# A change to a kernel

A Trainium2 kernel in Tile for eight cores. Each change is traced through the code before it is run; then its result is given, and at the end why.

## The inputs

From the reference program:

~~~python
kernel_name = 'mk_conv_preact_d4_conv_nchw256_r4_baff97'
~~~

The reference program's inputs, by name, type and shape, before any split over the cores:

~~~text
x: bfloat16 [32, 64, 28, 28]
L0_conv_fc1_w: bfloat16 [16, 64]
L0_conv_fc2_w: bfloat16 [256, 16]
L0_conv_fc2_b: bfloat16 [256]
L0_conv_weight: bfloat16 [4, 64, 64, 3, 3]
L1_conv_weight: bfloat16 [64, 64, 3, 3]
L1_conv_w_scale: bfloat16 [4]
L1_conv_ps_scale_p: bfloat16 [4]
L1_conv_ps_scale_n: bfloat16 [4]
L3_conv_w_proj: bfloat16 [192, 64]
L3_conv_b_proj: bfloat16 [192]
L3_conv_gn_w: bfloat16 [64]
L3_conv_gn_b: bfloat16 [64]
L3_conv_w_out: bfloat16 [64, 64]
L3_conv_b_out: bfloat16 [64]
~~~

## The kernel

This version passes the check below.

~~~python
import numpy as np
import ml_dtypes
import concourse.bass as bass
from concourse import mybir
from contextlib import ExitStack
F32 = mybir.dt.float32
BF = mybir.dt.bfloat16
FH = mybir.dt.float16
ALU = mybir.AluOpType
ACT = mybir.ActivationFunctionType
AX = mybir.AxisListType
NS = 4
HN = 392
MAGIC = 1536.0
ALPHA = 37.0 / 64.0
BETA = 56.0
AUG = BETA / (16 * ALPHA)
SUM_LO, SUM_HI = 1e-30, 1e34
def input_shard_spec():
    return {"x": (("core_a", "core_b", "hbm"), None, None, None)}
def _dct_const():
    n = 28
    v = np.arange(n)[:, None].astype(np.float64)
    j = np.arange(n)[None, :].astype(np.float64)
    f = np.cos(np.pi * (0.5 + j) * v / n) / np.sqrt(n) * np.where(v != 0, np.sqrt(2.0), 1.0)
    m = np.einsum("kh,vw->hwkv", f, f).reshape(784, 784)
    return np.ascontiguousarray(m.reshape(8, 98, 784).transpose(1, 0, 2)).astype(np.float16)
def _pack():
    p = np.arange(128)
    g = (p % 64) // 2
    parts = [("gm", (g[:, None] == g[None, :]) * 0.25, False), ("gmn", (g[:, None] == g[None, :]) * -0.25, False)]
    dgm = np.zeros((128, 64))
    dgm[p, p % 64] = np.where(p < 64, 1.0, -1.0)
    parts.append(("dgm", dgm, False))
    lo = (p % 32 < 16).astype(np.float64)
    cols = np.stack([np.where(p < 64, 1.0, -1.0), lo * 2 - 1, -ALPHA * (1 - lo), (p % 32 == 16) * 1.0, AUG * (1 - lo), 2 * AUG * (1 - lo), p < 64, p >= 64], 1)
    parts.append(("cols", cols, False))
    parts.append(("ident", np.eye(128), True))
    pm = np.zeros((128, 4, 128))
    for hf in range(2):
        for c in range(64):
            for t in range(2):
                pm[64 * hf + c, 2 * hf + t, 32 * (c // 16) + 16 * t + c % 16] = 1.0
    parts.append(("perm", pm.reshape(128, 512), True))
    parts.append(("id64", np.abs(dgm), True))
    vm = np.zeros((128, 4, 17))
    for h in range(4):
        vm[32 * h : 32 * h + 16, h] = 1.0
    parts.append(("vmask", vm.reshape(128, 68), True))
    off, where, blocks = 0, {}, []
    for name, a, is_bf in parts:
        if is_bf:
            w = np.ascontiguousarray(a.astype(ml_dtypes.bfloat16)).view(np.float32)
        else:
            w = a.astype(np.float32)
        where[name] = (off, w.shape[1], is_bf)
        blocks.append(w)
        off += w.shape[1]
    return np.ascontiguousarray(np.concatenate(blocks, 1)), where
def kernel(tc, ins, outs):
    nc = tc.nc
    out = outs[0]
    ins = {k: v[tuple(slice(None) for _ in v.shape)] for k, v in ins.items()}
    x = ins["x"]
    V, S, G, PE = nc.vector, nc.scalar, nc.gpsimd, nc.tensor
    pack_np, where = _pack()
    d_pack = nc.inline_tensor(pack_np, name="c_pack")
    d_dct = nc.inline_tensor(_dct_const(), name="c_dct")
    with ExitStack() as es:
        cp = es.enter_context(tc.tile_pool(name="cp", bufs=1))
        wp = es.enter_context(tc.tile_pool(name="wp", bufs=2))
        pp = es.enter_context(tc.tile_pool(name="pp", bufs=4))
        psS = es.enter_context(tc.tile_pool(name="psS", bufs=1, space=bass.MemoryType.PSUM))
        psP = es.enter_context(tc.tile_pool(name="psP", bufs=4, space=bass.MemoryType.PSUM))
        psO = es.enter_context(tc.tile_pool(name="psO", bufs=1, space=bass.MemoryType.PSUM))
        def ct(name, shape, dt=F32):
            return cp.tile(shape, dt, name=name)
        def pst(shape, dt=F32):
            return psP.tile(shape, dt, tag="pre", name="pre")
        xH = ct("xH", [128, NS, HN], BF)
        xD = ct("xD", [128, NS, 784], BF)
        xv = x.rearrange("s c h w -> c s (h w)")
        def ld_h(eng, a, b):
            if b == a + 1:
                eng.dma_start(out=xH[:, a], in_=xv[:, a].rearrange("c (f n) -> f c n", f=2))
            else:
                for f in range(2):
                    eng.dma_start(out=xH[64 * f : 64 * f + 64, a:b], in_=xv[:, a:b, f * HN : f * HN + HN])
        def ld_d(eng, a, b):
            if b == a + 1:
                eng.dma_start(out=xD[:, a], in_=xv[:, a].unsqueeze(0).to_broadcast([2, 64, 784]))
            else:
                for f in range(2):
                    eng.dma_start(out=xD[64 * f : 64 * f + 64, a:b], in_=xv[:, a:b])
        pack = ct("pack", [128, pack_np.shape[1]])
        w0n = ct("w0n", [128, 2, 576], BF)
        fc1n = ct("fc1n", [16, 2, 64], BF)
        fc2n = ct("fc2n", [128, 2, 16], BF)
        fc2T = ct("fc2T", [17, 256], BF)
        w1n = ct("w1n", [128, 576], BF)
        wn = ct("wn", [96, 2, 2, 64], BF)
        won = ct("won", [64, 2, 64], BF)
        rows = ct("rows", [1, 404], BF)
        dct = ct("dct", [98, 8, 784], FH)
        RO = {"b": (0, 192), "gw": (192, 64), "gb": (256, 64), "bo": (320, 64), "sw": (384, 4), "sp": (388, 4), "sn": (392, 4)}
        ld_h(nc.sync, 0, 1)
        nc.scalar.dma_start(out=pack[:], in_=d_pack[:, :])
        ld_d(nc.sync, 0, 1)
        nc.scalar.dma_start(out=fc1n[:], in_=ins["L0_conv_fc1_w"].unsqueeze(1).to_broadcast([16, 2, 64]))
        nc.sync.dma_start(out=fc2n[:], in_=ins["L0_conv_fc2_w"].rearrange("(k p) j -> p k j", p=128))
        nc.scalar.dma_start(out=w0n[:], in_=ins["L0_conv_weight"].rearrange("(kp k2) o i a b -> (k2 o) kp (i a b)", k2=2))
        nc.sync.dma_start(out=w1n[:], in_=ins["L1_conv_weight"].rearrange("o i a b -> o (i a b)").unsqueeze(0).to_broadcast([2, 64, 576]))
        nc.gpsimd.dma_start(out=fc2T[16:17, :], in_=ins["L0_conv_fc2_b"].unsqueeze(0))
        for nm, key in (("sw", "L1_conv_w_scale"), ("sp", "L1_conv_ps_scale_p"), ("sn", "L1_conv_ps_scale_n"), ("b", "L3_conv_b_proj"), ("gw", "L3_conv_gn_w"), ("gb", "L3_conv_gn_b"), ("bo", "L3_conv_b_out")):
            o, n = RO[nm]
            nc.gpsimd.dma_start(out=rows[:, o : o + n], in_=ins[key].unsqueeze(0))
        ld_h(nc.sync, 1, 2)
        ld_d(nc.sync, 1, 2)
        nc.sync.dma_start(out=dct[:], in_=d_dct[:, :, :])
        for b in range(2):
            nc.sync.dma_start(out=wn[:, b], in_=ins["L3_conv_w_proj"][96 * b : 96 * b + 96].unsqueeze(1).to_broadcast([96, 2, 64]))
        nc.sync.dma_start(out=won[:], in_=ins["L3_conv_w_out"].unsqueeze(1).to_broadcast([64, 2, 64]))
        ld_h(nc.sync, 2, 4)
        ld_d(nc.sync, 2, 4)
        def cview(name):
            o, n, is_bf = where[name]
            v = pack[:, o : o + n]
            return v.bitcast(BF) if is_bf else v
        gm, gmn, dgm, cols, ident, id64 = (cview(n) for n in ("gm", "gmn", "dgm", "cols", "ident", "id64"))
        perm = cview("perm").rearrange("p (k m) -> p k m", k=4)
        vmask = cview("vmask").rearrange("p (h d) -> p h d", h=4)
        sgn, sabs, kaug, vaug, qaug, qaug2 = (cols[:, i : i + 1] for i in range(6))
        k2mask = cols[:, 6:8]
        X0 = [ct(f"X0_{s}", [128, 30, 32], FH) for s in range(2)]
        X1 = [ct(f"X1_{s}", [128, 30, 32], FH) for s in range(2)]
        AG = [ct(f"AG_{s}", [128, 6, 64], FH) for s in range(2)]
        HB = [ct(f"HB_{s}", [17, 1], FH) for s in range(NS)]
        VT = [ct(f"VT_{s}", [128, 32], FH) for s in range(2)]
        kR = [ct(f"kR_{s}", [128, 128], FH) for s in range(NS)]
        kZ = [[ct(f"kZ_{s}_{h}", [128, 784], FH) for h in range(4)] for s in range(2)]
        PB = [ct(f"PB_{s}", [128, 768], BF) for s in range(4)]
        PT = [ct(f"PT_{s}", [128, 400 + 112], BF) for s in range(2)]
        epsv = ct("epsv", [1, 3])
        one1 = ct("one1", [1, 128])
        oneb = ct("oneb", [1, 128], BF)
        mhalf = ct("mhalf", [128, 1])
        magic_c = ct("magic_c", [128, 1])
        G.memset(mhalf[:], -0.5)
        V.memset(epsv[:], 0.0)
        V.memset(epsv[:, 1:2], 1e-5)
        V.memset(one1[:], 1.0)
        V.memset(oneb[:], 1.0)
        V.memset(magic_c[:], MAGIC)
        for s in range(NS):
            V.memset(HB[s][:], 1.0)
        for i in range(2):
            for b in (X0[i], X1[i]):
                V.memset(b[:, :, 0:2], 0.0)
                V.memset(b[:, :, 30:32], 0.0)
            V.memset(X0[i][:, 0:1], 0.0)
            V.memset(X0[i][:, 28:30], 0.0)
            V.memset(X1[i][:, 29:30], 0.0)
            V.memset(AG[i][64:128, 3:6], 0.0)
            V.memset(VT[i][:], 0.0)
            G.memset(PT[i][:, 400:512], 1.0)
        def zero_k():
            for s in range(NS):
                G.memset(kR[s][:].bitcast(F32), 0.0)
            yield
            for i in range(2):
                for h in range(4):
                    G.memset(kZ[i][h][:].bitcast(F32), 0.0)
                    yield
        fc1T = ct("fc1T", [128, 16], FH)
        fc2D = ct("fc2D", [17, 4, 2, 64], BF)
        W1 = ct("W1", [128, 6, 128], BF)
        sw32 = ct("sw32", [128, 12])
        sp32 = ct("sp32", [128, 4])
        sc1 = ct("sc1", [128, 4])
        DG = ct("DG", [128, 4, 64], BF)
        corr = ct("corr", [128, 1])
        WQ = ct("WQ", [128, 3, 4, 32], BF)
        brow = ct("brow", [1, 3, 4, 32], BF)
        bq = ct("bq", [128, 3])
        bq4 = ct("bq4", [128, 1])
        bvb = ct("bvb", [128, 4, 17], FH)
        WoT = ct("WoT", [128, 2, 64], BF)
        OT = [ct(f"OT_{s}", [128, 4, 128], BF) for s in range(2)]
        gwb = ct("gwb", [128, 4])
        def prep0():
            p = pst([128, 16], BF)
            PE.transpose(p[:], fc1n[:].rearrange("j d c -> j (d c)"), ident[0:16, 0:16])
            V.tensor_scalar(fc1T[:], p[:], 0.5, None, ALU.mult)
            p = pst([16, 2, 128], BF)
            for k in range(2):
                PE.transpose(p[:, k], fc2n[:, k], ident[:])
            V.tensor_copy(fc2T[0:16], p[:].rearrange("j k o -> j (k o)"))
            for k in range(4):
                V.tensor_copy(fc2D[:, k], fc2T[:, 64 * k : 64 * k + 64].unsqueeze(1).to_broadcast([17, 2, 64]))
        def prep1():
            p = pst([128, 12])
            PE.matmul(p[:], oneb[:], rows[:, 384:396], start=True, stop=True)
            V.tensor_copy(sw32[:], p[:])
            V.tensor_copy(sp32[0:64], sw32[0:64, 4:8])
            V.tensor_copy(sp32[64:128], sw32[64:128, 8:12])
            thr = ct("thr", [128, 3, 4])
            for i in range(3):
                V.tensor_scalar(thr[:, i], sw32[:, 0:4], 0.5 + i, None, ALU.mult)
            w1s = ct("w1s", [128, 4, 144], BF)
            V.tensor_scalar(w1s[:].rearrange("p g f -> p (g f)"), w1n[:], sgn, None, ALU.mult)
            wc = ct("wc", [128, 3, 4, 144], BF)
            for g in range(4):
                for i in range(3):
                    V.tensor_scalar(wc[:, i, g], w1s[:, g], thr[:, i, g : g + 1], None, ALU.is_ge if i == 1 else ALU.is_gt)
            yield
            V.tensor_tensor(wc[:, 0], wc[:, 0], wc[:, 1], ALU.add)
            wr = ct("wr", [128, 4, 144], BF)
            V.tensor_tensor(wr[:], wc[:, 0], wc[:, 2], ALU.add)
            w1q = ct("w1q", [128, 6, 4, 2, 16], BF)
            G.memset(w1q[:, 3:6, :, 1], 0.0)
            wr5 = wr[:].rearrange("p g (c a b) -> p b g c a", a=3, b=3)
            for t in range(3):
                for b in range(3):
                    V.tensor_copy(w1q[:, (0 if t < 2 else 3) + b, :, t % 2], wr5[:, b, :, :, t])
            yield
            for half in range(2):
                p = pst([128, 3, 128], BF)
                for i in range(3):
                    PE.transpose(p[:, i], w1q[:, 3 * half + i].rearrange("p g t c -> p (g t c)"), ident[:])
                S.copy(W1[:, 3 * half : 3 * half + 3], p[:])
            V.reciprocal(sc1[:], sp32[:])
            V.tensor_tensor(sc1[:], sw32[:, 0:4], sc1[:], ALU.mult)
            for g in range(4):
                V.tensor_scalar(DG[:, g], dgm, sp32[:, g : g + 1], None, ALU.mult)
            spd = ct("spd", [128, 4])
            V.tensor_tensor(spd[:], sw32[:, 8:12], sw32[:, 4:8], ALU.subtract)
            V.tensor_reduce(corr[:], spd[:], AX.X, ALU.add)
            V.tensor_scalar(corr[:], corr[:], MAGIC, None, ALU.mult)
        def prep3():
            p = pst([128, 2, 96], BF)
            for b in range(2):
                PE.transpose(p[:, b], wn[:, b].rearrange("r d c -> r (d c)"), ident[0:96, 0:96])
            V.memset(WQ[:, 1:3, :, 16:32], 0.0)
            pv = p[:].rearrange("p b (hh m d) -> p (b hh) m d", hh=2, m=3)
            V.tensor_copy(WQ[:, :, :, 0:16], pv.rearrange("p h m d -> p m h d"))
            V.tensor_copy(WQ[:, 0, :, 16:32], pv[:, :, 0])
            V.memset(brow[:], 0.0)
            rb = rows[:, 0:192].rearrange("o (h m d) -> o m h d", h=4, m=3)
            V.tensor_copy(brow[:, :, :, 0:16], rb)
            V.tensor_copy(brow[:, 0, :, 16:32], rb[:, 0])
            yield
            pb = pst([128, 6 + 68])
            for m in range(3):
                PE.matmul(pb[:, m : m + 1], brow[:, m].rearrange("o h d -> o (h d)"), oneb[:, 0:1], start=m == 0, stop=False, skip_group_check=True)
            for i, nm in enumerate(("gw", "gb", "bo")):
                o, n = RO[nm]
                PE.matmul(pb[:, 3 + i : 4 + i], dup[:, i], oneb[:, 0:1], start=False, stop=False, skip_group_check=True)
            PE.matmul(pb[:, 6:74], oneb[:], brow[:, 2, :, 0:17].rearrange("o h d -> o h d"), start=False, stop=True, skip_group_check=True)
            V.tensor_copy(bq[:], pb[:, 0:3])
            V.tensor_tensor(bq[:, 1:2], bq[:, 1:2], kaug, ALU.add)
            V.tensor_tensor(bq[:, 2:3], bq[:, 2:3], vaug, ALU.add)
            V.tensor_scalar(bq4[:], bq[:, 0:1], 4.0, qaug, ALU.mult, ALU.add)
            V.tensor_copy(gwb[:, 0:3], pb[:, 3:6])
            V.tensor_scalar(gwb[:, 3:4], pb[:, 5:6], 0.5, None, ALU.mult)
            V.memset(bvb[:], 1.0)
            V.tensor_copy(bvb[:, :, 0:16], pb[:, 6:74].rearrange("p (h d) -> p h d", d=17)[:, :, 0:16])
            p = pst([128, 64], BF)
            PE.transpose(p[:], won[:].rearrange("o d c -> o (d c)"), ident[0:64, 0:64])
            V.memset(WoT[:], 0.0)
            for k in range(2):
                V.tensor_copy(WoT[64 * k : 64 * k + 64, k], p[64 * k : 64 * k + 64])
                V.memset(OT[k][64:128, 3], 0.0)
        dup = ct("dup", [1, 3, 128], BF)
        def prep_dup():
            V.tensor_copy(dup[:].rearrange("o k (d c) -> o k d c", d=2), rows[:, 192:384].rearrange("o (k c) -> o k c", k=3).unsqueeze(2).to_broadcast([1, 3, 2, 64]))
        def stats(xin):
            st = wp.tile([128, 6], F32, name="st", bufs=4)
            V.bn_stats(st[:], xin)
            mv = wp.tile([128, 2], F32, name="mv", bufs=4)
            V.bn_aggr(mv[:], st[:])
            V.scalar_tensor_tensor(mv[:, 1:2], mv[:, 0:1], mv[:, 0:1], mv[:, 1:2], ALU.mult, ALU.add)
            yield
            pg = pst([128, 3])
            PE.matmul(pg[:], one1[:], epsv[:], start=True, stop=False, skip_group_check=True)
            PE.matmul(pg[:, 0:2], gm, mv[:], start=False, stop=False, skip_group_check=True)
            PE.matmul(pg[:, 2:3], gmn, mv[:, 0:1], start=False, stop=True, skip_group_check=True)
            g2 = pg
            var = wp.tile([128, 1], F32, name="var", bufs=4)
            V.tensor_scalar(var[:], g2[:, 0:1], g2[:, 2:3], g2[:, 1:2], ALU.mult, ALU.add)
            r = wp.tile([128, 1], F32, name="r", bufs=4)
            G.tensor_tensor(r[:], var[:], mhalf[:], ALU.pow)
            nm = wp.tile([128, 1], F32, name="nm", bufs=4)
            V.tensor_tensor(nm[:], g2[:, 2:3], r[:], ALU.mult)
            yield
            return r, nm, mv
        x1 = [ct(f"x1_{s}", [128, HN]) for s in range(NS)]
        x2 = [ct(f"x2_{s}", [128, HN]) for s in range(NS)]
        x3 = [ct(f"x3_{s}", [128, HN]) for s in range(NS)]
        y3 = [ct(f"y3_{s}", [128, HN]) for s in range(NS)]
        oH = ct("oH", [128, NS, HN], BF)
        okc = ct("okc", [128, NS])
        def stage0(s):
            X = X0[s % 2]
            r, nm, mv = yield from stats(xH[:, s])
            pl = wp.tile([128, 1], FH, name="pl")
            V.tensor_scalar(pl[:], mv[:, 0:1], r[:, 0:1], nm[:, 0:1], ALU.mult, ALU.add)
            ph = pst([16, 1])
            PE.matmul(ph[:], fc1T[:], pl[:], start=True, stop=True)
            V.tensor_scalar(HB[s][0:16], ph[:], 0.0, None, ALU.max)
            py = pst([128, 4])
            for i in range(4):
                PE.matmul(py[:, i : i + 1], fc2D[:, i].rearrange("j d o -> j (d o)"), HB[s][:], start=i == 0, stop=i == 3, skip_group_check=True)
            mx = wp.tile([128, 1], F32, name="mx")
            V.tensor_reduce(mx[:], py[:], AX.X, ALU.max)
            ey = wp.tile([128, 4], F32, name="ey")
            V.tensor_scalar(ey[:], py[:], mx[:, 0:1], None, ALU.subtract)
            S.activation(ey[:], ey[:], ACT.Exp, scale=0.25)
            xd = xD[:, s].rearrange("p (h w) -> p h w", w=28)
            V.tensor_scalar(X[0:64, 1:29, 2:30], xd[0:64], r[0:64, 0:1], nm[0:64, 0:1], ALU.mult, ALU.add)
            V.tensor_scalar(X[64:128, 0:28, 2:30], xd[64:128], r[64:128, 0:1], nm[64:128, 0:1], ALU.mult, ALU.add)
            yield
            sm = wp.tile([128, 1], F32, name="sm")
            V.tensor_reduce(sm[:], ey[:], AX.X, ALU.add)
            V.reciprocal(sm[:], sm[:])
            dg = wp.tile([128, 2, 64], FH, name="dg")
            eo = wp.tile([128, 2, 2], F32, name="eo")
            V.tensor_tensor(eo[:], ey[:].rearrange("p (a b) -> p a b", b=2), k2mask.unsqueeze(1).to_broadcast([128, 2, 2]), ALU.mult)
            V.tensor_reduce(ey[:, 0:2], eo[:], AX.X, ALU.add)
            for kp in range(2):
                V.tensor_scalar(dg[:, kp], id64, ey[:, kp : kp + 1], sm[:, 0:1], ALU.mult, ALU.mult)
            pa = pst([128, 6, 64])
            w0v = w0n[:].rearrange("p kp (i a) -> p kp i a", a=9)
            for t in range(2):
                for dx in range(3):
                    for kp in range(2):
                        PE.matmul(pa[64 * t : 64 * t + 64, dx], w0v[:, kp, :, 3 * t + dx], dg[:, kp], start=dx == 0 and kp == 0, stop=t == 1 and dx == 2 and kp == 1, skip_group_check=True)
            for dx in range(3):
                for kp in range(2):
                    PE.matmul(pa[0:64, 3 + dx], w0v[:, kp, :, 6 + dx], dg[:, kp], start=False, stop=dx == 2 and kp == 1, skip_group_check=True)
            ag = AG[s % 2]
            V.tensor_copy(ag[:, 0:3], pa[:, 0:3])
            (S.copy if s == 0 else V.tensor_copy)(ag[0:64, 3:6], pa[0:64, 3:6])
            yield
            pc = pst([128, HN])
            for sl in range(6):
                for hf in range(2):
                    r0 = 14 * hf + (2 if sl >= 3 else 0)
                    c0 = sl % 3 + 1
                    PE.matmul(pc[64 * hf : 64 * hf + 64], ag[:, sl], X[:, r0 : r0 + 14, c0 : c0 + 28], start=sl == 0, stop=sl == 5)
            V.tensor_tensor(x1[s][:], pc[:], xH[:, s], ALU.add)
            yield
        def stage1(s):
            X = X1[s % 2]
            r, nm, _ = yield from stats(x1[s][:])
            xp = wp.tile([128, 14, 28], FH, name="xp")
            V.tensor_scalar(xp[:], x1[s][:].rearrange("p (h w) -> p h w", w=28), r[:, 0:1], nm[:, 0:1], ALU.mult, ALU.add)
            pA = pst([128, 15, 28])
            PE.matmul(pA[:, 0:14], perm[:, 1], xp[:], start=True, stop=False, skip_group_check=True)
            PE.matmul(pA[:, 1:15], perm[:, 0], xp[:], start=False, stop=False, skip_group_check=True)
            PE.matmul(pA[:, 14:15], perm[:, 3], xp[:, 0:1], start=False, stop=True, skip_group_check=True)
            pB = pst([128, 14, 28])
            PE.matmul(pB[:], perm[:, 2], xp[:], start=True, stop=False, skip_group_check=True)
            PE.matmul(pB[:, 0:13], perm[:, 3], xp[:, 1:14], start=False, stop=True, skip_group_check=True)
            V.tensor_copy(X[:, 0:15, 2:30], pA[:])
            (S.copy if s < 2 else V.tensor_copy)(X[:, 15:29, 2:30], pB[:])
            yield
            qs = [wp.tile([128, 4, HN], FH, name="q", bufs=3) for _ in range(2)]
            items = [(hf, g) for hf in range(2) for g in range(4)]
            n_ev = 0
            for i0 in range(0, 8, 4):
                grp = items[i0 : i0 + 4]
                pcs = [pst([128, HN]) for _ in grp]
                for sl in range(6):
                    for (hf, g), pc in zip(grp, pcs):
                        r0 = 14 * hf + (2 if sl >= 3 else 0)
                        c0 = sl % 3 + 1
                        PE.matmul(pc[:], W1[32 * g : 32 * g + 32, sl], X[32 * g : 32 * g + 32, r0 : r0 + 14, c0 : c0 + 28], start=sl == 0, stop=sl == 5)
                for (hf, g), pc in zip(grp, pcs):
                    if n_ev % 2 and s < 2:
                        S.activation(qs[hf][:, g], pc[:], ACT.Identity, scale=sc1[:, g : g + 1], bias=magic_c[:, 0:1])
                    else:
                        V.tensor_scalar(qs[hf][:, g], pc[:], sc1[:, g : g + 1], MAGIC, ALU.mult, ALU.add)
                    n_ev += 1
                    if g == 3:
                        V.tensor_scalar(qs[hf][:], qs[hf][:], MAGIC + 127.0, MAGIC - 128.0, ALU.min, ALU.max)
                yield
            pq = pst([128, HN])
            for g in range(4):
                for hf in range(2):
                    PE.matmul(pq[64 * hf : 64 * hf + 64], DG[:, g], qs[hf][:, g], start=g == 0, stop=g == 3)
            V.scalar_tensor_tensor(x2[s][:], pq[:], corr[:, 0:1], x1[s][:], ALU.add, ALU.add)
            yield
        def stage2(s):
            xb = wp.tile([128, HN], BF, name="xb")
            (S.copy if s < 2 else G.tensor_copy)(xb[:], x2[s][:])
            pt = pst([98, 4, 128], BF)
            for b in range(4):
                PE.transpose(pt[:, b], xb[:, 98 * b : 98 * b + 98], ident[:])
            xT = wp.tile([98, 4, 128], BF, name="xT")
            (S.copy if s < 2 else V.tensor_copy)(xT[:], pt[:])
            yield
            r, nm, _ = yield from stats(x2[s][:])
            pd = pst([128, HN])
            for i in range(8):
                hf, b = divmod(i, 4)
                for ch in range(2):
                    PE.matmul(pd[64 * ch : 64 * ch + 64], xT[:, b, 64 * hf : 64 * hf + 64], dct[:, i, ch * HN : ch * HN + HN], start=i == 0, stop=i == 7)
            V.scalar_tensor_tensor(x3[s][:], pd[:], r[:, 0:1], x2[s][:], ALU.mult, ALU.add)
            V.scalar_tensor_tensor(x3[s][0:64, 0:1], nm[0:64], 28.0, x3[s][0:64, 0:1], ALU.mult, ALU.add)
            yield
        kT = [ct(f"kT_{s}", [128, 784], FH) for s in range(NS)]
        qA = [ct(f"qA_{s}", [128, 784], FH) for s in range(NS)]
        VV = [ct(f"VV_{s}", [128, 6, 4, 17], BF) for s in range(NS)]
        VR = [ct(f"VR_{s}", [128, 4, 17], BF) for s in range(NS)]
        def stage3(s):
            r, nm, _ = yield from stats(x3[s][:])
            a = wp.tile([128, 2], F32, name="a3")
            b = wp.tile([128, 1], F32, name="b3")
            V.tensor_tensor(a[:, 0:1], r[:], gwb[:, 0:1], ALU.mult)
            V.scalar_tensor_tensor(b[:], nm[:], gwb[:, 0:1], gwb[:, 1:2], ALU.mult, ALU.add)
            xn = wp.tile([128, HN], FH, name="xn3")
            V.tensor_scalar(xn[:], x3[s][:], a[:, 0:1], b[:, 0:1], ALU.mult, ALU.add)
            yield
            q0 = wp.tile([128, 784], FH, name="q0")
            for m in (1, 0):
                for hf in range(2):
                    p = pst([128, HN])
                    c = slice(hf * HN, hf * HN + HN)
                    PE.matmul(p[:], WQ[64 * hf : 64 * hf + 64, m].rearrange("p h d -> p (h d)"), xn[64 * hf : 64 * hf + 64], start=True, stop=True)
                    if m == 0:
                        if s == 0 and hf:
                            S.activation(q0[:, c], p[:], ACT.Identity, scale=4.0, bias=bq4[:, 0:1])
                        else:
                            V.tensor_scalar(q0[:, c], p[:], 4.0, bq4[:, 0:1], ALU.mult, ALU.add)
                    elif s == 0 and hf:
                        S.activation(kT[s][:, c], p[:], ACT.Identity, bias=bq[:, 1:2])
                    else:
                        V.tensor_scalar(kT[s][:, c], p[:], bq[:, 1:2], None, ALU.add)
                yield
            V.tensor_scalar(qA[s][:], q0[:], sabs, qaug2, ALU.mult, ALU.add)
            V.tensor_tensor(qA[s][:], qA[s][:], q0[:], ALU.max)
            for h in range(4):
                r = slice(32 * h, 32 * h + 32)
                (V if h % 2 == 0 else G).tensor_copy(kZ[s % 2][h][r], kT[s][r])
            yield
            pv = [pst([128, 3, 68]) for _ in range(2)]
            for j in range(3):
                for hf in range(2):
                    PE.matmul(pv[hf][:, j], xn[64 * hf : 64 * hf + 64, 128 * j : 128 * j + 128], WQ[64 * hf : 64 * hf + 64, 2, :, 0:17], start=j == 0, stop=j == 2, skip_group_check=True)
            for hf in range(2):
                V.tensor_tensor(VV[s][:, 3 * hf : 3 * hf + 3].rearrange("p j h d -> p j (h d)"), pv[hf][:], bvb[:].rearrange("p h d -> p (h d)").unsqueeze(1).to_broadcast([128, 3, 68]), ALU.add)
            yield
            vt = VT[s % 2]
            for hf in range(2):
                pr = pst([128, 8])
                PE.matmul(pr[:], WQ[64 * hf : 64 * hf + 64, 2].rearrange("p h d -> p (h d)"), xn[64 * hf : 64 * hf + 64, 384:392], start=True, stop=True)
                V.tensor_scalar(vt[:, 8 * hf : 8 * hf + 8], pr[:], bq[:, 2:3], None, ALU.add)
            vtt = wp.tile([128, 32], FH, name="vtt")
            V.transpose(vtt[:], vt[:])
            V.tensor_tensor(VR[s][:], vtt[:, 0:17].unsqueeze(1).to_broadcast([128, 4, 17]), vmask, ALU.mult)
            for h in range(4):
                G.tensor_copy(kR[s][32 * h : 32 * h + 32, 32 * h : 32 * h + 16].rearrange("p (f n) -> p f n", f=2), kT[s][32 * h : 32 * h + 32].rearrange("p (f n) -> p f n", f=2)[:, :, 384:392])
            yield
            G.tensor_scalar(a[:, 1:2], a[:, 0:1], 1.0, None, ALU.add)
            G.tensor_scalar(y3[s][:], x3[s][:], a[:, 1:2], b[:, 0:1], ALU.mult, ALU.add)
            yield
        S3 = psS.tile([128, 1536], F32, tag="S", name="S3")
        slot_n = [0]
        def attn(s):
            po = psO.tile([128, 7, 68], F32, tag="O", name="po")
            pt_ = PT[s % 2]
            vrem = VR[s][:].rearrange("p h d -> p (h d)")
            def sslot():
                o = 768 * (slot_n[0] % 2)
                slot_n[0] += 1
                return o
            def st(lhsT, o):
                for c0, c1 in ((0, 512), (512, 768)) if o == 0 else ((0, 256), (256, 768)):
                    PE.matmul(S3[:, o + c0 : o + c1], lhsT, qA[s][:, c0:c1], start=True, stop=True)
            def kcols(j):
                k0 = (j // 3) * HN + 128 * (j % 3)
                return slice(k0, k0 + 128)
            def av(pb, u):
                for it in range(6):
                    c = pb[:, 128 * it : 128 * it + 128]
                    if u is None:
                        PE.matmul(po[:, it], c, vrem, start=it == 0, stop=False, skip_group_check=True)
                    else:
                        h, j = u
                        PE.matmul(po[:, it, 17 * h : 17 * h + 17], c, VV[s][:, j, h], start=False, stop=False, skip_group_check=True)
            def av_tail():
                for n, (h, j) in enumerate(units[1:]):
                    PE.matmul(po[:, 6, 17 * h : 17 * h + 17], pt_[:, 16 * n : 16 * n + 128], VV[s][:, j, h], start=False, stop=n == 23, skip_group_check=True)
            units = [None] + [(h, j) for j in range(6) for h in range(4)]
            pend = []
            for n, u in enumerate(units):
                o = sslot()
                st(kR[s][:] if u is None else kZ[s % 2][u[0]][:, kcols(u[1])], o)
                pb = PB[slot_n[0] % 4]
                S.activation(pb[:], S3[:, o : o + 768], ACT.Exp)
                pend.append(lambda pb=pb, u=u: av(pb, u))
                if len(pend) > 1:
                    pend.pop(0)()
                if n == 3:
                    o = sslot()
                    for m, (h, j) in enumerate(units[1:]):
                        PE.matmul(S3[:, o + 16 * m : o + 16 * m + 16], kZ[s % 2][h][:, kcols(j)], qA[s][:, 768:784], start=True, stop=True, skip_group_check=True)
                    PE.matmul(S3[:, o + 384 : o + 400], kR[s][:], qA[s][:, 768:784], start=True, stop=True, skip_group_check=True)
                    S.activation(pt_[:, 0:400], S3[:, o : o + 400], ACT.Exp)
                    pend.append(lambda: (PE.matmul(po[:, 6], pt_[:, 384:512], vrem, start=False, stop=False, skip_group_check=True), av_tail()))
                yield
            for f in pend:
                f()
            pov = po[:].rearrange("p t (h d) -> p (t h) d", d=17)
            sums = wp.tile([128, 28], F32, name="sums")
            V.tensor_copy(sums[:], pov[:, :, 16])
            rs = wp.tile([128, 28], F32, name="rs")
            V.reciprocal(rs[:], sums[:])
            on = wp.tile([128, 28, 16], BF, name="on")
            V.tensor_tensor(on[:], pov[:, :, 0:16], rs[:].unsqueeze(2).to_broadcast([128, 28, 16]), ALU.mult)
            onv = on[:].rearrange("p th d -> p (th d)")
            yield
            pt = pst([128, 4, 128], BF)
            for i in range(4):
                n = 128 if i < 3 else 64
                PE.transpose(pt[0:n, i], onv[:, 128 * i : 128 * i + n], ident[:])
            oT = OT[s % 2]
            V.tensor_copy(oT[:, 0:3], pt[:, 0:3])
            V.tensor_copy(oT[0:64, 3, 0:16], pt[0:64, 3, 0:16])
            yield
            pw = pst([128, HN])
            pieces = [(0, 0, 128), (1, 128, 256), (2, 256, 384), (3, 384, 392), (3, 392, 512), (4, 512, 640), (5, 640, 768), (6, 768, 784)]
            seen = [False, False]
            for it, t0, t1 in pieces:
                par, hf = it % 2, t0 // HN
                PE.matmul(pw[64 * hf : 64 * hf + 64, t0 - HN * hf : t1 - HN * hf], WoT[:, par], oT[:, it // 2, t0 - 128 * it : t1 - 128 * it], start=not seen[hf], stop=t1 in (HN, 784), skip_group_check=True)
                seen[hf] = True
            th = wp.tile([128, HN], FH, name="th")
            S.activation(th[:], pw[:], ACT.Tanh, scale=0.5, bias=gwb[:, 3:4])
            zb = wp.tile([128, HN], F32, name="zb")
            V.tensor_scalar(zb[:], pw[:], gwb[:, 2:3], 0.5, ALU.add, ALU.mult)
            V.scalar_tensor_tensor(zb[:], th[:], 1.0, zb[:], ALU.add, ALU.mult)
            V.tensor_tensor(oH[:, s], zb[:], y3[s][:], ALU.add)
            t1_ = wp.tile([128, 28], F32, name="t1_")
            V.tensor_scalar(t1_[:], sums[:], SUM_LO, None, ALU.is_gt)
            V.scalar_tensor_tensor(t1_[:], sums[:], SUM_HI, t1_[:], ALU.is_lt, ALU.mult)
            V.tensor_reduce(okc[:, s : s + 1], t1_[:], AX.X, ALU.min)
            yield
        def chain(*gens):
            for g in gens:
                yield from g
        def run(g):
            for _ in g:
                pass
        def weave(*gens):
            gens = list(gens)
            while gens:
                for g in list(gens):
                    try:
                        next(g)
                    except StopIteration:
                        gens.remove(g)
        def prep_rest():
            prep_dup()
            yield
            yield from prep3()
        prep0()
        weave(stage0(0), prep1(), zero_k())
        weave(chain(stage1(0), stage2(0)), prep_rest(), stage0(1))
        weave(stage3(0), stage1(1))
        for s in range(NS):
            work = []
            if s + 1 < NS:
                work += [stage2(s + 1), stage3(s + 1)]
            if s + 2 < NS:
                work += [stage0(s + 2), stage1(s + 2)]
            weave(attn(s), chain(*work[:2]), chain(*work[2:]))
        every = ct("every", [128, 8, NS * HN], BF)
        with tc.collective(replica_groups=[list(range(8))], shared_outs=[every[:]], sems=1) as cc:
            (recv,) = cc.sems
            cc.remote_dma_broadcast_einops(every[:], oH[:].rearrange("p s n -> p (s n)"), remote_sem=recv, repeat="R p f -> S p R f")
            cc.wait_inc(recv, 16, acquire=[every[:]])
        ov = out.rearrange("b c h w -> c b (h w)")
        for r in range(0, 8, 2):
            for hf in range(2):
                nc.sync.dma_start(out=ov[:, 4 * r : 4 * r + 8, hf * HN : hf * HN + HN], in_=every[64 * hf : 64 * hf + 64, r : r + 2].rearrange("p r (s n) -> p (r s) n", s=NS))
~~~

## The check

Each version is built for the chip and then run in the instruction-level simulator with its race detector on. The run must end, and the outputs must be finite and agree with the reference within bounds. A version can fail by a data race, a semaphore race, a deadlock, NaN or inf, wrong values, a read of memory that it has not written, or a refusal by the build. The simulator fills memory that was never written with NaN and refuses most reads of bytes that still belong to an earlier tile. Tile gives a tile its slot at its first write; tiles of one tag take their slots in the order in which the code first writes them, while other ready work may be reordered; a deadlock over slots is found when the kernel is built. The race detector takes semaphore waits and drains, with what follows from them, as order. Queue order serves between TensorE's matmuls and transposes, except in the row-tile case below; on another engine it does not order a compute instruction's write after an earlier compute instruction's read, whatever the distance. It also counts as data races, when nothing orders them, two engines on one PSUM bank and 32-partition quadrant, reads included; two matmuls from different row tiles of one tiling mode into one bank and quadrant; and two Pool instructions in which different Q7 cores both read or both write the same 16 partitions, the cores being counted from each operand's start partition. A wait on an engine's compute instruction covers its earlier compute instructions. Most reads of SBUF or PSUM bytes last written under another tensor's name are refused, padding included.

## Change 1, to the kernel above

~~~diff
--- before.py
+++ after.py
@@ -70,8 +70,8 @@
         cp = es.enter_context(tc.tile_pool(name="cp", bufs=1))
         wp = es.enter_context(tc.tile_pool(name="wp", bufs=2))
         pp = es.enter_context(tc.tile_pool(name="pp", bufs=4))
-        psS = es.enter_context(tc.tile_pool(name="psS", bufs=1, space=bass.MemoryType.PSUM))
-        psP = es.enter_context(tc.tile_pool(name="psP", bufs=4, space=bass.MemoryType.PSUM))
+        psS = es.enter_context(tc.tile_pool(name="psS", bufs=2, space=bass.MemoryType.PSUM))
+        psP = es.enter_context(tc.tile_pool(name="psP", bufs=3, space=bass.MemoryType.PSUM))
         psO = es.enter_context(tc.tile_pool(name="psO", bufs=1, space=bass.MemoryType.PSUM))
         def ct(name, shape, dt=F32):
             return cp.tile(shape, dt, name=name)
@@ -138,8 +138,7 @@
         VT = [ct(f"VT_{s}", [128, 32], FH) for s in range(2)]
         kR = [ct(f"kR_{s}", [128, 128], FH) for s in range(NS)]
         kZ = [[ct(f"kZ_{s}_{h}", [128, 784], FH) for h in range(4)] for s in range(2)]
-        PB = [ct(f"PB_{s}", [128, 768], BF) for s in range(4)]
-        PT = [ct(f"PT_{s}", [128, 400 + 112], BF) for s in range(2)]
+        PB = [ct(f"PB_{s}", [128, 896], BF) for s in range(4)]
         epsv = ct("epsv", [1, 3])
         one1 = ct("one1", [1, 128])
         oneb = ct("oneb", [1, 128], BF)
@@ -162,7 +161,8 @@
             V.memset(X1[i][:, 29:30], 0.0)
             V.memset(AG[i][64:128, 3:6], 0.0)
             V.memset(VT[i][:], 0.0)
-            G.memset(PT[i][:, 400:512], 1.0)
+        for i in range(4):
+            G.memset(PB[i][:, 784:896], 1.0)
         def zero_k():
             for s in range(NS):
                 G.memset(kR[s][:].bitcast(F32), 0.0)
@@ -367,8 +367,8 @@
             qs = [wp.tile([128, 4, HN], FH, name="q", bufs=3) for _ in range(2)]
             items = [(hf, g) for hf in range(2) for g in range(4)]
             n_ev = 0
-            for i0 in range(0, 8, 4):
-                grp = items[i0 : i0 + 4]
+            for i0 in range(0, 8, 3):
+                grp = items[i0 : i0 + 3]
                 pcs = [pst([128, HN]) for _ in grp]
                 for sl in range(6):
                     for (hf, g), pc in zip(grp, pcs):
@@ -464,53 +464,36 @@
             G.tensor_scalar(a[:, 1:2], a[:, 0:1], 1.0, None, ALU.add)
             G.tensor_scalar(y3[s][:], x3[s][:], a[:, 1:2], b[:, 0:1], ALU.mult, ALU.add)
             yield
-        S3 = psS.tile([128, 1536], F32, tag="S", name="S3")
-        slot_n = [0]
+        unit_n = [0]
         def attn(s):
             po = psO.tile([128, 7, 68], F32, tag="O", name="po")
-            pt_ = PT[s % 2]
             vrem = VR[s][:].rearrange("p h d -> p (h d)")
-            def sslot():
-                o = 768 * (slot_n[0] % 2)
-                slot_n[0] += 1
-                return o
-            def st(lhsT, o):
-                for c0, c1 in ((0, 512), (512, 768)) if o == 0 else ((0, 256), (256, 768)):
-                    PE.matmul(S3[:, o + c0 : o + c1], lhsT, qA[s][:, c0:c1], start=True, stop=True)
             def kcols(j):
                 k0 = (j // 3) * HN + 128 * (j % 3)
                 return slice(k0, k0 + 128)
-            def av(pb, u):
-                for it in range(6):
+            def av(pb, u, last):
+                for it in range(7):
                     c = pb[:, 128 * it : 128 * it + 128]
                     if u is None:
                         PE.matmul(po[:, it], c, vrem, start=it == 0, stop=False, skip_group_check=True)
                     else:
                         h, j = u
-                        PE.matmul(po[:, it, 17 * h : 17 * h + 17], c, VV[s][:, j, h], start=False, stop=False, skip_group_check=True)
-            def av_tail():
-                for n, (h, j) in enumerate(units[1:]):
-                    PE.matmul(po[:, 6, 17 * h : 17 * h + 17], pt_[:, 16 * n : 16 * n + 128], VV[s][:, j, h], start=False, stop=n == 23, skip_group_check=True)
+                        PE.matmul(po[:, it, 17 * h : 17 * h + 17], c, VV[s][:, j, h], start=False, stop=last, skip_group_check=True)
             units = [None] + [(h, j) for j in range(6) for h in range(4)]
             pend = []
             for n, u in enumerate(units):
-                o = sslot()
-                st(kR[s][:] if u is None else kZ[s % 2][u[0]][:, kcols(u[1])], o)
-                pb = PB[slot_n[0] % 4]
-                S.activation(pb[:], S3[:, o : o + 768], ACT.Exp)
-                pend.append(lambda pb=pb, u=u: av(pb, u))
+                p = psS.tile([128, 1024], F32, tag="S", name="ps")
+                lhsT = kR[s][:] if u is None else kZ[s % 2][u[0]][:, kcols(u[1])]
+                for c0, c1 in ((0, 512), (512, 784)):
+                    PE.matmul(p[:, c0:c1], lhsT, qA[s][:, c0:c1], start=True, stop=True)
+                pb = PB[unit_n[0] % 4]
+                unit_n[0] += 1
+                S.activation(pb[:, 0:784], p[:, 0:784], ACT.Exp)
+                pend.append((pb, u, n == 24))
                 if len(pend) > 1:
-                    pend.pop(0)()
-                if n == 3:
-                    o = sslot()
-                    for m, (h, j) in enumerate(units[1:]):
-                        PE.matmul(S3[:, o + 16 * m : o + 16 * m + 16], kZ[s % 2][h][:, kcols(j)], qA[s][:, 768:784], start=True, stop=True, skip_group_check=True)
-                    PE.matmul(S3[:, o + 384 : o + 400], kR[s][:], qA[s][:, 768:784], start=True, stop=True, skip_group_check=True)
-                    S.activation(pt_[:, 0:400], S3[:, o : o + 400], ACT.Exp)
-                    pend.append(lambda: (PE.matmul(po[:, 6], pt_[:, 384:512], vrem, start=False, stop=False, skip_group_check=True), av_tail()))
+                    av(*pend.pop(0))
                 yield
-            for f in pend:
-                f()
+            av(*pend.pop(0))
             pov = po[:].rearrange("p t (h d) -> p (t h) d", d=17)
             sums = wp.tile([128, 28], F32, name="sums")
             V.tensor_copy(sums[:], pov[:, :, 16])
~~~

### Trace

1. Hunks in order.
 - Pools: psS goes from bufs 1 to 2, psP from 4 to 3; psO is unchanged.
 - PB tiles go from [128, 768] to [128, 896] BF; the PT tiles are deleted.
 - The memset of `PT[i][:, 400:512]` becomes four memsets of `PB[i][:, 784:896]`.
 - stage1 groups go from 4 to 3 items, tag "pre".
 - attn: persistent `S3` and its slots become a rotating [128, 1024] tile of tag "S". Scores cover 784 columns, exp writes `pb[:, 0:784]`, and `av` runs seven blocks. The tail code is removed and `stop` is moved.

2. Does PSUM still fit? A "S" tile has 1024 fp32 = 4096 B, two banks; two slots make 4. The largest "pre" tile is [128, 15, 28] fp32 = 1680 B, one bank; three slots make 3. `po` is 7·68·4 = 1904 B, one bank. The sum is 4 + 3 + 1 = 8 banks, exactly what there is. Before it was 6144 B = 3, plus 4, plus 1. SBUF: PB gains 4·256 = 1024 B per partition and PT gives back 2·1024 B, so use shrinks.

3. Can three "pre" slots deadlock? The dangerous case is a tile held across a `yield` while another generator takes slots. Sites:
 - stats: `pg` is written after the first yield, and its last reader `V.tensor_tensor(nm[:], g2[:, 2:3], ...)` precedes the second.
 - stage0: `ph`, `py`, `pa` and `pc` are each consumed before the next yield.
 - stage1: `pA` and `pB` (two) are copied out before the yield; `pq` is alone.
 - stage2: `pt` and `pd` likewise.
 - stage3: `pv` is two tiles, both consumed by `VV` before the yield.
 - prep3: `p` is read before its yield; later `pb`, then `p`.
 - attn: `pt`, then `pw`, each inside one segment.
 The most live at once is the stage1 group, which is now three. Its first writes come at sl=0 in order pc0, pc1, pc2, and each needs only the release of tiles whose last readers stand earlier in the code. No cycle forms.

4. Do the stage1 groups still cover all items? `range(0, 8, 3)` gives 0, 3, 6: (0,0),(0,1),(0,2); then (0,3),(1,0),(1,1); then (1,2),(1,3). Eight evacuations. The clamp `if g == 3` for hf=0 follows item (0,3), after g=0..2 were written; for hf=1 it follows (1,3). `n_ev` keeps its count across groups, so each item keeps its engine. "q" has bufs 3 with two tiles per call, qs[0] first written in group one and qs[1] in group two; only one stage1 runs in any weave.

5. Row tiles in that loop: `W1[32 * g : 32 * g + 32, sl]` uses row tile g, and interleaved items write different tiles. Could two row tiles meet in one bank? Within a group there are three separate banks. A slot reused from another g is first written after the evacuation that waited for its last matmul, so a semaphore chain lies between them. The Trainium skill's PSUM page names the row-tile hazard for one bank at the same time; that does not arise here.

6. One extra yield in stage1 shifts the weave. Does any read now precede its write in code order? Each weave ends before the next begins. Beside attn(s) run stage2/3(s+1) and stage0/1(s+2). attn(s) reads `kZ[s % 2]`, `VR[s]`, `qA[s]`; stage3(s+1) writes the other parity of kZ and its own VR and qA. W1 and DG come from prep1, finished in the first weave. In stage1, `r` and `nm` are used up at `xp`, before the lengthened loop, so the bufs=4 tags are held no longer.

7. Score matmuls: `((0, 512), (512, 784))`. Column 512 is byte 2048, the start of the tile's second bank, so each matmul stays in one bank, with 512 and 272 columns. Both have start=True, and each clears only its own bank. qA is written over all 784 columns by `V.tensor_scalar(qA[s][:], ...)`. kR and kZ are zero-filled on all partitions and then partly overwritten. The exp reads `p[:, 0:784]`, exactly the written columns; 784:1024 is never read.

8. Slot trips: n=0 takes slot 0, n=1 slot 1, and n=2 takes slot 0 after the exp of n=0 releases it. n=24 is in slot 0; the next attn starts in slot 1. While ScalarE reads one slot, TensorE writes the other pair of banks. Formerly the two 768 halves shared a middle bank; now they share none, so no collision arises.

9. PB: unit_n 0 uses PB[0], 1 PB[1], 4 PB[0]; n=24 of attn(0) uses PB[0], attn(1) starts at PB[1]. `av` of unit n is emitted at n+1, so four buffers suffice, and Tile orders the exp after the older `av` readers on the same tensor.

10. Block it=6 reads `pb[:, 768:896]`. Who writes those bytes? Columns 768:784 come from the exp, and 784:896 from `G.memset(PB[i][:, 784:896], 1.0)`. 16 + 112 = 128: nothing is unwritten. The memset is emitted before any attn, and Tile waits on it across engines. The four Pool memsets all start at partition 0, so each core keeps its own partitions; the tiles differ too.

11. What lands in `po[:, 6]`? Rows 0..15 are the true last 16 queries. Rows 16..127 sum V with weight 1, finite; their column 16 is the sum of ones, a positive finite number, so `reciprocal` gives no inf. The consumer copies only `pt[0:64, 3, 0:16]`, 16 queries. The old tail computed the same sum for those queries: 24 units plus the remainder. The new block adds remainder once through u=None and each unit once.

12. Accumulation bits: u=None emits it=0 with start=True, clearing the whole bank in all four quadrants; it=1..6 find clear bits and overwrite. Units 1..24 accumulate in 17-column slices. Nothing else starts in that bank until the next `po`, which waits for the VectorE readers. Is it a fault that `stop` is set only on h=3 slices? The Trainium skill's PSUM page says last_mm acts as 0x0, and every call has skip_group_check=True.

13. The pend queue: append, then pop when length exceeds 1; after n=24 exactly one entry is left, `(pb, (3, 5), True)`, taken by the final `av(*pend.pop(0))`. The removed names `S3`, `slot_n`, `PT`, `pt_`, `av_tail` and `sslot` have no remaining use in the printed code.

14. Weighing: the riskiest new access is the block-6 read of PB past the exp output, closed by the memset of 784:896. The next is three "pre" slots, closed by the group of three and by no tile living across a yield. No fault was found, so a pass is the forecast.

Verdict before the run: it passes the check (chance of passing: 93 in 100).

### Result

The version passed the check.

## Why change 1 passed

A near version produced NaN or inf:

~~~text
concourse.bass_interp.WorkerFailure: Worker process crashed during simulation: 1 (exit code 1), 2 (exit code 1), 3 (exit code 1), 4 (exit code 1), 5 (exit code 1), 6 (exit code 1), 7 (exit code 1), 8 (exit code 1)
Worker 1 raised bass_rust.NonfiniteError: rs_1414 has 3584 nonfinite elements, 6.25%
(The other workers' errors are in this exception's `raised`, and on stderr.)
~~~

From that version to this one:

~~~diff
--- before.py
+++ after.py
@@ -163,5 +163,5 @@
             V.memset(VT[i][:], 0.0)
         for i in range(4):
-            G.memset(PB[i][:, 784:896].bitcast(F32), 1.0)
+            G.memset(PB[i][:, 784:896], 1.0)
         def zero_k():
             for s in range(NS):
~~~

The weakest place is query block 6. `av` now runs `for it in range(7)` over `pb[:, 128 * it : 128 * it + 128]`, so block 6 takes columns 768:896, while `S.activation(pb[:, 0:784], ...)` fills only 768:784 of them. The other 112 columns become rows 16..127 of `po[:, 6]`. `V.reciprocal(rs[:], sums[:])` covers those rows too, although the output later uses only `pt[0:64, 3, 0:16]`. `G.memset(PB[i][:, 784:896], 1.0)` gives each row weight 1 against 784 keys whose column 16 is 1, so every sum is 784 and its reciprocal is finite.

The near version wrote the same bytes through `.bitcast(F32)`. An fp32 1.0 is 0x3F800000. Read back as bf16, its low half is 0.0 and its high half 1.0, so every second of the 112 columns held 0. That makes 56 rows with sum 0, in 4 heads of block 6: 224 infinite reciprocals. `rs` has 128·28 = 3584 elements, and 224 is 6.25% of them, the message's percentage; its 3584 nonfinite elements are 224·16, since `rs` is read through `to_broadcast([128, 28, 16])`.

The deciding rule comes from the code: a fill other than zero must leave the bytes of its value in the dtype in which the matmul reads it; the zero fills of `kR` and `kZ` through `.bitcast(F32)` are the same bytes in either dtype. The message confirms it.

On a chip. No chip run of this version is shown, and a pass in the simulator leaves that open.

The trace in hindsight. Steps 10 and 11 decided it: the first found the writer of `PB` columns 784:896, and the second showed that weight 1 keeps column 16 positive before `reciprocal`. The recount gives 784 for that sum: 6 units of 128 keys plus 16 remainder keys per head. The pass settles the doubts of steps 2, 3 and 12: eight PSUM banks fit, three "pre" slots do not deadlock, and the placing of `stop` is accepted. The list in step 3 leaves out `prep0`, `prep1` and some tiles of stage3, all of which are consumed before the next yield.

To carry over. When a matmul's block is widened past the computed columns, check that the padding's bytes hold the fill value in the dtype in which it is read and that every discarded row still gives a finite value in the steps that cover it, such as a reciprocal of row sums.
